# A change to a kernel

A Trainium2 kernel in Tile. Each change is traced through the code before it is run; then its result is given, and at the end why.

## The kernel

This version passes the check below. Parts that the changes do not touch are left out, as marked.

~~~python
from contextlib import ExitStack
import concourse.bass as bass
import concourse.tile as tile
from concourse import mybir
from concourse._compat import with_exitstack
F32 = mybir.dt.float32
BF = mybir.dt.bfloat16
I32 = mybir.dt.int32
AF = mybir.ActivationFunctionType
ALU = mybir.AluOpType
AX = mybir.AxisListType
PSUM = bass.MemoryType.PSUM
DRAM = bass.MemoryType.DRAM
HEADS = 8
DIM = 16
SCALE = 0.25
EPS = 1e-5
SLOPE = 0.1
FAR = 1e30
@with_exitstack
def general_path(ctx: ExitStack, tc: tile.TileContext, x, src, dst, edge_attr,
                              edge_weight, Wq, bq, Wk, bk, Wv, bv, Wo, bo, lam, out):
    nc = tc.nc
    N, F = x.shape
    E = src.shape[0]
    P = 128
    NH = -(-N // P)
    NREST = N - (NH - 1) * P
    NPART, NFIN = 14, 7
    assert F == P and NH % NPART == 0 and NH % NFIN == 0
    J = E // P
    EREST = E - J * P
    B = 4
    assert J % B == 0 and 0 < EREST < P
    C = 16
    SB = P * C
    NS = -(-E // (4 * SB))
    Q = NS * SB
    R = 32
    LOG, ATT, DST = 24, 24, 25
    consts = ctx.enter_context(tc.tile_pool(name="consts", bufs=1))
    dram = ctx.enter_context(tc.tile_pool(name="dram", bufs=1, space=DRAM))
    q_table = dram.tile([NH * P, F], F32, name="q_table")
    ordered = dram.tile([4 * Q, R], F32, name="ordered")
    states = dram.tile([4 * Q, 3 * R], F32, name="states")
    jp = consts.tile([P, P], I32, name="jp")
    nc.gpsimd.iota(jp, pattern=[[1, P]], base=0, channel_multiplier=-1)
    ident = consts.tile([P, P], F32, name="ident")
    nc.vector.tensor_scalar(ident, jp, 0.0, None, op0=ALU.is_equal)
    ident_b = consts.tile([P, P], BF, name="ident_b")
    nc.vector.tensor_copy(ident_b, ident)
    ident_hi = consts.tile([P, P], BF, name="ident_hi")
    nc.vector.tensor_scalar(ident_hi, ident, float(P), None, op0=ALU.mult)
    earlier = consts.tile([P, P], F32, name="earlier")
    nc.vector.tensor_scalar(earlier, jp, 0.0, None, op0=ALU.is_lt)
    later = consts.tile([P, P], F32, name="later")
    nc.vector.tensor_scalar(later, jp, 0.0, None, op0=ALU.is_gt)
    slots = consts.tile([P, P], BF, name="slots")
    nc.gpsimd.iota(slots, pattern=[[1, P]], base=0, channel_multiplier=0,
                   allow_small_or_imprecise_dtypes=True)
    ones = consts.tile([1, P], F32, name="ones")
    nc.vector.memset(ones, 1.0)
    eps = consts.tile([P, 1], F32, name="eps")
    nc.vector.memset(eps, EPS)
    x_sb = consts.tile([P, NH, F], F32, name="x_sb")
    v_sb = consts.tile([P, NH, F], F32, name="v_sb")
    start = consts.tile([P, NH], F32, name="start")
    end = consts.tile([P, NH], F32, name="end")
    degree = consts.tile([P, NH], F32, name="degree")
    def node_rows(t, lo, hi):
        return t[lo * P:hi * P, :].rearrange("(h p) f -> p h f", p=P)
# ... lines 72 to 76 left out
    wqv = consts.tile([P, 2, F], F32, name="wqv")
    wk = consts.tile([P, F], F32, name="wk")
    wo = consts.tile([P, F], F32, name="wo")
    bqv = consts.tile([1, 2, F], F32, name="bqv")
    bk_row = consts.tile([1, B, F], F32, name="bk_row")
    bo_row = consts.tile([1, B, F], F32, name="bo_row")
# ... lines 83 to 87 left out
    with tc.tile_pool(name="wload", bufs=2) as wload, \
            tc.tile_pool(name="wps", bufs=2, space=PSUM) as wps:
        for w, to in ((Wq, wqv[:, 0, :]), (Wv, wqv[:, 1, :]), (Wk, wk), (Wo, wo)):
            w_in = wload.tile([P, F], F32, name="w_in")
            nc.sync.dma_start(w_in, w)
            w_ps = wps.tile([P, F], F32, name="w_ps")
            nc.tensor.transpose(w_ps, w_in, ident)
            nc.scalar.copy(to, w_ps)
    edges = tc.alloc_tile_pool(name="edges", bufs=1)
    def per_edge(t, to):
        nc.sync.dma_start(to[:, :J], t[:J * P].rearrange("(p j) -> p j", p=P))
        nc.sync.dma_start(to[:EREST, J:], t[J * P:].rearrange("(p j) -> p j", j=1))
    src_i = edges.tile([P, J + 1], I32, name="src_i")
    dst_i = edges.tile([P, J + 1], I32, name="dst_i")
    att = edges.tile([P, J + 1], F32, name="att")
    dst_f = edges.tile([P, J + 1], F32, name="dst_f")
    lo_b = edges.tile([P, J + 1], BF, name="lo_b")
    hi_b = edges.tile([P, J + 1], BF, name="hi_b")
    with tc.tile_pool(name="prep", bufs=1) as prep:
        nc.vector.memset(dst_i[:, J:], 0)
        per_edge(dst, dst_i)
        part = prep.tile([P, J + 1], I32, name="part")
# ... lines 110 to 112 left out
        part = prep.tile([P, J + 1], I32, name="part2")
        nc.vector.tensor_single_scalar(part, dst_i, 7, op=ALU.logical_shift_right)
        nc.vector.tensor_copy(hi_b, part)
        per_edge(src, src_i)
        weight = prep.tile([P, J + 1], F32, name="weight")
        nc.vector.memset(weight[:, J:], 1.0)
        per_edge(edge_weight.rearrange("e o -> (e o)"), weight)
        lam_sb = prep.tile([P, 1], F32, name="lam_sb")
        nc.sync.dma_start(lam_sb, lam[None, :].to_broadcast([P, 1]))
        nc.gpsimd.tensor_tensor(att, weight, lam_sb.to_broadcast([P, J + 1]), op=ALU.pow)
        blank = prep.tile([P, C * R], F32, name="blank")
# ... lines 124 to 126 left out
    def one_hots(pool, j, nb, p):
        oh_lo = pool.tile([P, B, P], BF, name="oh_lo")
        oh_hi = pool.tile([P, B, NH], BF, name="oh_hi")
        for b in range(nb):
            nc.vector.tensor_scalar(oh_lo[:p, b, :], slots[:p, :], lo_b[:p, j + b:j + b + 1], None,
                                    op0=ALU.is_equal)
            nc.vector.tensor_scalar(oh_hi[:p, b, :], slots[:p, :NH], hi_b[:p, j + b:j + b + 1], None,
                                    op0=ALU.is_equal)
        return oh_lo, oh_hi
    with tc.tile_pool(name="node", bufs=2) as node, \
            tc.tile_pool(name="node_ps", bufs=2, space=PSUM) as node_ps, \
            tc.tile_pool(name="hist", bufs=4) as hist, \
            tc.tile_pool(name="hist_ps", bufs=1, space=PSUM) as hist_ps:
        for lo in range(0, NH, NPART):
            mean = node.tile([P, NPART, 2], F32, name="mean")
            inv = node.tile([P, NPART, 1], F32, name="inv")
            for i in range(NPART):
                stats = node.tile([P, 6], F32, name="stats", bufs=4)
# ... lines 145 to 148 left out
            q_sb = node.tile([P, NPART, F], F32, name="q_sb")
            for i in range(NPART):
                h = node.tile([P, F], F32, name="h", bufs=3)
                nc.vector.tensor_scalar(h, x_sb[:, lo + i, :], mean[:, i, 0:1], inv[:, i, :],
                                        op0=ALU.subtract, op1=ALU.mult)
                h_ps = node_ps.tile([P, P], F32, name="h_ps")
                nc.tensor.transpose(h_ps, h, ident)
                hT = node.tile([P, P], F32, name="hT", bufs=3)
                nc.scalar.activation(hT, h_ps, AF.Relu)
                qv_ps = node_ps.tile([P, 2, F], F32, name="qv_ps")
                nc.tensor.matmul(qv_ps, ones, bqv, start=True, stop=False)
                nc.tensor.matmul(qv_ps, hT, wqv, start=False, stop=True)
                nc.scalar.copy(q_sb[:, i, :], qv_ps[:, 0, :])
                nc.scalar.copy(v_sb[:, lo + i, :], qv_ps[:, 1, :])
            nc.sync.dma_start(node_rows(q_table, lo, lo + NPART), q_sb)
        counts = hist_ps.tile([P, NH], F32, name="counts")
        for j, nb, p in groups:
# ... lines 166 to 170 left out
        zeros = hist.tile([P, NH], F32, name="zeros", bufs=1)
        nc.vector.memset(zeros, 0.0)
        upto = hist.tile([P, NH], F32, name="upto", bufs=1)
        nc.vector.tensor_tensor_scan(upto, degree, zeros, 0.0, op0=ALU.add, op1=ALU.add)
        before_ps = hist_ps.tile([P, 1], F32, name="before_ps")
        nc.tensor.matmul(before_ps, later, upto[:, NH - 1:NH], start=True, stop=True)
        before = hist.tile([P, 1], F32, name="before", bufs=1)
        nc.vector.tensor_copy(before, before_ps)
        nc.vector.tensor_scalar(end, upto, before, None, op0=ALU.add)
        nc.vector.tensor_sub(start, end, degree)
    def to_rows(pool, at, shape, name):
        p = shape[0]
        a = pool.tile([P] + shape[1:], I32, name=name + "_a")
        b = pool.tile([P] + shape[1:], I32, name=name + "_b")
        c = pool.tile([P] + shape[1:], I32, name=name + "_c")
        nc.vector.tensor_scalar(a[:p], at, P - 1, 4, op0=ALU.bitwise_and, op1=ALU.logical_shift_left)
        nc.vector.tensor_scalar(b[:p], at, 7, C - 1, op0=ALU.logical_shift_right, op1=ALU.bitwise_and)
        nc.vector.tensor_scalar(c[:p], at, 11, 11, op0=ALU.logical_shift_right,
                                op1=ALU.logical_shift_left)
        nc.vector.tensor_tensor(a[:p], a[:p], b[:p], op=ALU.bitwise_or)
        nc.vector.tensor_tensor(a[:p], a[:p], c[:p], op=ALU.bitwise_or)
        return a
    with tc.tile_pool(name="work", bufs=3) as work, \
            tc.tile_pool(name="tables", bufs=3) as tables, \
            tc.tile_pool(name="edge_ps", bufs=1, space=PSUM) as edge_ps:
        whole = edge_attr[:J * P, :].rearrange("(p j) f -> p j f", p=P)
        table = start
        for j, nb, p in groups:
            ea = work.tile([P, B, F], F32, name="ea", bufs=4)
            if j < J:
                nc.sync.dma_start(ea, whole[:, j:j + nb, :])
            else:
                nc.sync.dma_start(ea[:p, 0, :], edge_attr[J * P:, :])
            qq = work.tile([P, B, 2, F], F32, name="qq", bufs=4)
            for b in range(nb):
                for i, idx in ((0, src_i), (1, dst_i)):
                    nc.gpsimd.indirect_dma_start(
                        out=qq[:p, b, i, :], out_offset=None, in_=q_table,
                        in_offset=bass.IndirectOffsetOnAxis(ap=idx[:p, j + b:j + b + 1], axis=0))
            oh_lo, oh_hi = one_hots(work, j, nb, p)
            loT_ps = edge_ps.tile([P, B, P], BF, name="loT_ps")
            added_ps = edge_ps.tile([P, B, NH], F32, name="added_ps")
            same_ps = edge_ps.tile([P, B, P], F32, name="same_ps")
            for b in range(nb):
# ... lines 215 to 217 left out
                nc.tensor.matmul(same_ps[:p, b, :p], lo_b[:p, j + b:j + b + 1].to_broadcast([p, p]),
                                 ident_b[:p, :p], start=True, stop=False)
                nc.tensor.matmul(same_ps[:p, b, :p], hi_b[:p, j + b:j + b + 1].to_broadcast([p, p]),
                                 ident_hi[:p, :p], start=False, stop=True)
            loT = work.tile([P, B, P], F32, name="loT", bufs=2)
            nc.scalar.copy(loT[:, :nb, :p], loT_ps[:, :nb, :p])
            first_ps = edge_ps.tile([P, B, NH], F32, name="first_ps")
            nexts = tables.tile([P, B, NH], F32, name="nexts")
            at = work.tile([P, 2, B], F32, name="at")
            for b in range(nb):
# ... lines 228 to 230 left out
                same = work.tile([P, P], F32, name="same", bufs=2)
# ... lines 232 to 235 left out
            for b in range(nb):
                own = work.tile([P, NH], F32, name="own", bufs=2)
# ... lines 238 to 240 left out
            place = work.tile([P, B], I32, name="place")
            nc.vector.tensor_add(place[:p, :nb], at[:p, 0, :nb], at[:p, 1, :nb])
            row = to_rows(work, place[:p, :nb], [p, nb], "row")
            eT_ps = edge_ps.tile([P, B, P], F32, name="eT_ps", bufs=2)
            for b in range(nb):
                nc.tensor.transpose(eT_ps[:, b, :p], ea[:p, b, :], ident[:p, :p])
            eT = work.tile([P, B, P], F32, name="eT", bufs=2)
            nc.scalar.copy(eT[:, :nb, :p], eT_ps[:, :nb, :p])
            k_ps = edge_ps.tile([P, B, F], F32, name="k_ps", bufs=2)
            nc.tensor.matmul(k_ps[:p, :nb, :], ones[:, :p], bk_row[:, :nb, :], start=True, stop=False)
            for b in range(nb):
                nc.tensor.matmul(k_ps[:p, b, :], eT[:, b, :p], wk, start=False, stop=(b == nb - 1))
            prod = work.tile([P, B, 3, F], F32, name="prod", bufs=2)
            nc.vector.tensor_mul(prod[:p, :nb, 0:2, :], qq[:p, :nb, :, :],
                                 k_ps[:p, :nb, None, :].to_broadcast([p, nb, 2, F]))
            nc.vector.tensor_mul(prod[:p, :nb, 2, :], qq[:p, :nb, 0, :], qq[:p, :nb, 1, :])
            line = work.tile([P, B, R], F32, name="line")
            nc.vector.tensor_reduce(line[:p, :nb, :LOG],
# ... lines 259 to 263 left out
            for b in range(nb):
                put = nc.gpsimd.indirect_dma_start(
                    out=ordered, out_offset=bass.IndirectOffsetOnAxis(ap=row[:p, b:b + 1], axis=0),
                    in_=line[:p, b, :], in_offset=None)
                tc.declare_no_dep(put.ins, group="puts", reason="each edge has a row of its own")
                tc.add_to_no_dep_group("puts", put.ins)
    edges.release()
    W = 512
    NB = W // P
    lists = ordered.rearrange("(g s e c) r -> s e g (c r)", g=4, s=NS, e=P)
    kept = states.rearrange("(g s e c) r -> s e g c r", g=4, s=NS, e=P)
    with tc.tile_pool(name="scan", bufs=2) as scan, \
            tc.tile_pool(name="scan_ps", bufs=2, space=PSUM) as scan_ps, \
            tc.tile_pool(name="back_ps", bufs=2, space=PSUM) as back_ps:
        last_d, last_m, last_den, last_num = None, None, None, None
        for s in range(NS):
            ls = scan.tile([P, 4, C, R], F32, name="ls", bufs=3)
            nc.sync.dma_start(ls.rearrange("p g c r -> p g (c r)"), lists[s])
            for c0 in range(0, C, NB):
                logit = scan.tile([P, NB, 4 * R], F32, name="logit")
                weight = scan.tile([P, NB, 4 * R], F32, name="weight")
                node_id = scan.tile([P, NB, 4 * R], F32, name="node_id")
# ... lines 286 to 289 left out
                l_ps = scan_ps.tile([P, W], F32, name="l_ps")
                a_ps = scan_ps.tile([P, W], F32, name="a_ps")
                d_ps = scan_ps.tile([P, W], F32, name="d_ps")
# ... lines 293 to 297 left out
                d = scan.tile([P, W + 1], F32, name="d")
                m = scan.tile([P, W + 1], F32, name="m")
                if last_d is None:
                    nc.vector.memset(d[:, 0:1], -1.0)
                    nc.vector.memset(m[:, 0:1], 0.0)
                else:
                    nc.scalar.copy(d[:, 0:1], last_d)
                    nc.scalar.copy(m[:, 0:1], last_m)
                nc.scalar.copy(d[:, 1:], d_ps)
                cut = scan.tile([P, W], F32, name="cut")
                nc.vector.tensor_tensor(cut, d[:, 1:], d[:, :W], op=ALU.not_equal)
                far = scan.tile([P, W], F32, name="far")
                nc.scalar.mul(far, cut, -FAR)
                nc.vector.tensor_tensor_scan(m[:, 1:], far, l_ps, m[:, 0:1], op0=ALU.add, op1=ALU.max)
                fall = scan.tile([P, W], F32, name="fall")
                nc.gpsimd.tensor_tensor(fall, m[:, :W], far, op=ALU.add)
                nc.gpsimd.tensor_tensor(fall, fall, m[:, 1:], op=ALU.subtract)
                keep = scan.tile([P, W], F32, name="keep")
                nc.scalar.activation(keep, fall, AF.Exp, scale=SCALE)
                e = scan.tile([P, W], F32, name="e")
                nc.vector.tensor_sub(e, l_ps, m[:, 1:])
                nc.scalar.activation(e, e, AF.Exp, scale=SCALE)
                ew = scan.tile([P, W], F32, name="ew")
                nc.vector.tensor_mul(ew, e, a_ps)
                den = scan.tile([P, W], F32, name="den")
                num = scan.tile([P, W], F32, name="num")
                nc.vector.tensor_tensor_scan(den, keep, e, 0.0 if last_den is None else last_den,
                                             op0=ALU.mult, op1=ALU.add)
                nc.vector.tensor_tensor_scan(num, keep, ew, 0.0 if last_num is None else last_num,
                                             op0=ALU.mult, op1=ALU.add)
                last_d, last_m = d[:, W:], m[:, W:]
                last_den, last_num = den[:, W - 1:], num[:, W - 1:]
                ts = scan.tile([P, 4, NB, 3, R], F32, name="ts", bufs=3)
                for i, t in enumerate((m[:, 1:], den, num)):
                    t_ps = back_ps.tile([P, NB, 4, R], F32, name="t_ps")
# ... lines 333 to 338 left out
    with tc.tile_pool(name="ends", bufs=1) as ends, \
            tc.tile_pool(name="fin", bufs=2) as fin, \
            tc.tile_pool(name="fin_ps", bufs=2, space=PSUM) as fin_ps:
        valid = ends.tile([P, 4, NH], F32, name="valid")
        pen = ends.tile([P, 4, NH], F32, name="pen")
        spot = ends.tile([P, 4, NH], I32, name="spot")
        some = ends.tile([P, NH], F32, name="some")
        nc.vector.tensor_scalar(some, degree, 0.0, None, op0=ALU.is_gt)
        for g in range(4):
            s_g = fin.tile([P, NH], F32, name="s_g")
            e_g = fin.tile([P, NH], F32, name="e_g")
# ... lines 350 to 356 left out
        for lo in range(0, NH, NFIN):
            st = fin.tile([P, NFIN, 4, 3 * R], F32, name="st", bufs=3)
            for i in range(NFIN):
                for g in range(4):
                    nc.gpsimd.indirect_dma_start(
                        out=st[:, i, g, :], out_offset=None, in_=states,
                        in_offset=bass.IndirectOffsetOnAxis(ap=rows[:, g, lo + i:lo + i + 1], axis=0))
            part = slice(lo, lo + NFIN)
            top = fin.tile([P, NFIN, LOG], F32, name="top")
            for g in range(4):
# ... lines 367 to 369 left out
                if g == 0:
                    nc.vector.tensor_copy(top, m_g)
                else:
                    nc.vector.tensor_max(top, top, m_g)
            sums = fin.tile([P, 2, NFIN, LOG], F32, name="sums")
            for g in range(4):
                w_g = fin.tile([P, NFIN, LOG], F32, name="w_g")
                nc.vector.tensor_sub(w_g, st[:, :, g, 0:LOG], top)
                nc.scalar.activation(w_g, w_g, AF.Exp, scale=SCALE)
                for i in range(2):
# ... lines 380 to 382 left out
                    else:
                        t_g = fin.tile([P, NFIN, LOG], F32, name="t_g")
# ... lines 385 to 388 left out
            score = fin.tile([P, NFIN, HEADS], F32, name="score")
# ... lines 390 to 393 left out
            h = fin.tile([P, NFIN, F], F32, name="h")
# ... lines 395 to 398 left out
            y = fin.tile([P, NFIN, F], F32, name="y")
            for i in range(0, NFIN, B):
                nb = min(B, NFIN - i)
                h_ps = fin_ps.tile([P, B, P], F32, name="h_ps")
                for b in range(nb):
                    nc.tensor.transpose(h_ps[:, b, :], h[:, i + b, :], ident)
                hT = fin.tile([P, B, P], F32, name="hT")
                nc.scalar.copy(hT[:, :nb], h_ps[:, :nb])
                o_ps = fin_ps.tile([P, B, F], F32, name="o_ps")
                nc.tensor.matmul(o_ps[:, :nb, :], ones, bo_row[:, :nb, :], start=True, stop=False)
                for b in range(nb):
                    nc.tensor.matmul(o_ps[:, b, :], hT[:, b, :], wo, start=False, stop=(b == nb - 1))
                o = fin.tile([P, B, F], F32, name="o")
                nc.scalar.copy(o[:, :nb], o_ps[:, :nb])
# ... lines 413 to 420 left out
def ordered_path(ctx: ExitStack, tc: tile.TileContext, flag, x, src, dst, edge_attr, edge_weight,
                 Wq, bq, Wk, bk, Wv, bv, Wo, bo, lam, out):
    nc = tc.nc
    N, F = x.shape
    E = src.shape[0]
    P = 128
    NI = -(-N // P)
    NP = P * NI
    BE, JN = 512, 4
    NB = -(-E // BE)
    S = 5
    T = (NB + S - 1) // S
    G = T - 1
    RB = 4
    RW = NB // RB
    RC = RB * BE
    EL = E - (NB - 1) * BE
    assert S * G + 1 == NB and NB % RB == 0 and EL % JN == 0
    W = 42
    K3 = 3 * W
    H3 = 3 * HEADS
    R = S * H3
    NU, CU = NI // 2, 7
    CH = 2 * CU
    UN = 2 * P
    LAST = N // 2 - (NU - 1) * P
    assert NI % 2 == 0 and NU % CU == 0 and N % 2 == 0 and 96 <= LAST < P
    START, RATE, NEAR = round(G * BE * N / E), BE * N // E, 90
    def parts_of(u):
        return [s for s in range(S)
                if (s == 0 or START * s + RATE - NEAR < UN * (u + 1))
                and (s == S - 1 or UN * u < START * (s + 1) + RATE + NEAR)]
    def stored_at(u):
        of = parts_of(u)
        t = -(-(UN * (u + 1) + NEAR - START * of[0]) // RATE)
        return t + 2 if len(of) == 1 and t < T else None
    dram = ctx.enter_context(tc.tile_pool(name="dram", bufs=1, space=DRAM))
    q_table = dram.tile([NP, F], F32, name="q_table")
    q3_table = dram.tile([3 * NP, F], BF, name="q3_table")
    rel_d = dram.tile([NB, BE], BF, name="rel_d")
    ends_d = dram.tile([NB, JN, P], BF, name="ends_d")
    fa_d = dram.tile([NB, 4, BE], BF, name="fa_d")
    sums = [dram.tile([NP, 2 * H3], F32, name=f"sums{i}") for i in range(S)]
    consts = ctx.enter_context(tc.tile_pool(name="consts", bufs=1))
    jp = consts.tile([P, P], I32, name="jp")
    nc.gpsimd.iota(jp, pattern=[[1, P]], base=0, channel_multiplier=-1)
    ident = consts.tile([P, P], F32, name="ident")
    nc.vector.tensor_scalar(ident, jp, 0.0, None, op0=ALU.is_equal)
    third = consts.tile([P, 1], F32, name="third")
    threes = consts.tile([P, W], F32, name="threes")
# ... lines 471 to 474 left out
    before = consts.tile([P, 1], F32, name="before")
    nc.vector.tensor_scalar(before, third, -1.0, None, op0=ALU.mult)
    ones3 = consts.tile([3, P], BF, name="ones3")
    nc.vector.memset(ones3, 1.0)
    spread = consts.tile([4 * S, 2, R], BF, name="spread")
    mine = consts.tile([4 * S, S, H3], F32, name="mine")
# ... lines 481 to 487 left out
    eps = consts.tile([P, 1], F32, name="eps")
    nc.vector.memset(eps, EPS)
    wq, wv, wk, wo = [consts.tile([P, F], F32, name=n) for n in ("wq", "wv", "wk", "wo")]
    b3 = consts.tile([3, 3, F], BF, name="b3")
    bv3, bk3, bo3 = [b3[:, i, None, :].to_broadcast([3, JN, F]) for i in range(3)]
    bq_all = consts.tile([P, F], F32, name="bq_all")
    inv = consts.tile([P, NI], F32, name="inv")
    shift = consts.tile([P, NI], F32, name="shift")
    blank = consts.tile([P, 2 * 2 * H3], F32, name="blank")
    nc.vector.memset(blank, 0.0)
    src_i = consts.tile([P, NB, JN], I32, name="src_i")
    K4 = 1 + S * JN
    shows = consts.tile([K4, JN, S, W], BF, name="shows")
    ends_t = [consts.tile([K4, P], BF, name=f"ends_t{i}") for i in range(2)]
    for to in ends_t:
        nc.vector.memset(to[0:1, :], 1.0)
    bases = consts.tile([1, T, S], I32, name="bases")
    tops = consts.tile([1, T, S], I32, name="tops")
    LOOK, QQ, AHEAD, EA = 9, 11, 6, 7
    edges = ctx.enter_context(ExitStack())
    gath = edges.enter_context(tc.tile_pool(name="gath", bufs=QQ))
    load = edges.enter_context(tc.tile_pool(name="load", bufs=2))
    pinned = {}
    def pin(inst):
        engine = str(inst.ins.engine)
        if engine in pinned:
            tc.add_manual_dep(inst.ins, pinned[engine], mybir.DependencyInfo(
                mybir.DependencyClass.NoSync, mybir.DependencyReason.DATA), reason="in order")
        pinned[engine] = inst.ins.name
        return inst
    def rows_in(to, t, q):
        top, cut = (RW - 1) * RC, 96
        pin(q.dma_start(to[0:cut, :], t[:cut * RC].rearrange("(r c) -> r c", c=RC)))
        pin(q.dma_start(to[cut:RW - 1, :], t[cut * RC:top].rearrange("(r c) -> r c", c=RC)))
        pin(q.dma_start(to[RW - 1:RW, :E - top], t[None, top:E]))
    qqs, st, eas, behind, base_v = {}, {}, {}, {}, {}
    def block_rows(t):
        lo = t if t < G else t - 1
        return lo, slice(0, S * G) if t < G else slice(1, S * G + 1)
    def fetch(t):
        if t >= T:
            return
        at, part = block_rows(t)
        relb = load.tile([K3, S, BE], BF, name="relb")
        pin(nc.sync.dma_start(relb, rel_d[part].rearrange("(s b) e -> s b e", b=G)
                              [None, :, at, :].to_broadcast([K3, S, BE])))
        fa = load.tile([4 * S, BE], BF, name="fa", bufs=4)
        for s in range(S):
            pin(nc.sync.dma_start(fa[4 * s:4 * s + 4], fa_d[s * G + t]))
        _, base_v[t] = nc.values_load_multi_w_load_instructions(
            bases[0:1, t, 0:S], engines=[mybir.EngineType.SP], min_val=0, max_val=N - 1,
            skip_runtime_bounds_check_because="the indices of nodes are below N")
        st[t] = dict(relb=relb, fa=fa)
    def fetch_rows(t):
        if t >= T:
            return
        win = st[t]["win"] = load.tile([K3, S, F], BF, name="win")
        for s in range(S):
            pin(nc.sync.dma_start(win[:, s, :], q3_table[bass.ds(base_v[t][s] * 3, K3), :]))
    def fetch_edges(g):
        if g < S * T:
            ea = load.tile([P, JN * F], F32, name="ea", bufs=EA)
            b0 = (g % S * G + g // S) * BE
            n = min(BE, E - b0)
            if n < BE:
                nc.vector.memset(ea, 0.0)
            pin(nc.sync.dma_start(ea[:n // JN, :],
                                  edge_attr[b0:b0 + n, :].rearrange("(p j) f -> p (j f)", j=JN)))
            eas[g] = ea
    def gather(g):
        if g < S * T:
            qq = gath.tile([P, JN, 2, F], F32, name="qq")
            for j in range(JN):
                rows = pin(nc.gpsimd.indirect_dma_start(
                    out=qq[:, j, 0, :], out_offset=None, in_=q_table,
                    in_offset=bass.IndirectOffsetOnAxis(
                        ap=src_i[:, g % S * G + g // S, j:j + 1], axis=0)))
                if (g - LOOK, j) in behind:
                    tc.add_manual_dep(rows.ins, behind[g - LOOK, j], mybir.DependencyInfo(
                        mybir.DependencyClass.Sync, mybir.DependencyReason.SCHED_ONLY),
                        reason="close behind the products")
            qqs[g] = qq
    def units(t, lo, n, c):
        return t[lo * 2 * P:(lo + n) * 2 * P, :].rearrange("(u p k) c -> p u (k c)", p=P, k=2)
    def nodes_in(to, lo, n, q):
        to = to.rearrange("p (u k) f -> p u (k f)", k=2)
        full = min(lo + n, NU - 1) - lo
        if full < n:
            nc.gpsimd.memset(to[96:, full:, :], 0.0)
            pin(q.dma_start(to[:LAST, full, :],
                            x[(NU - 1) * 2 * P:, :].rearrange("(p k) f -> p (k f)", k=2)))
        pin(q.dma_start(to[:, :full, :], units(x, lo, full, F)))
    with tc.tile_pool(name="prep", bufs=1) as prep, \
            tc.tile_pool(name="node", bufs=2) as node, \
            tc.tile_pool(name="prep_ps", bufs=2, space=PSUM) as prep_ps, \
            tc.tile_pool(name="node_ps", bufs=3, space=PSUM) as node_ps:
        lam_sb = prep.tile([RW, 1], F32, name="lam_sb")
        pin(nc.sync.dma_start(lam_sb, lam[None, :].to_broadcast([RW, 1])))
        w_in = prep.tile([P, 4, F], F32, name="w_in")
        pin(nc.sync.dma_start(w_in[:, 0, :], Wq))
        src_r = prep.tile([RW, RC], I32, name="src_r", tag="step")
        nc.gpsimd.memset(src_r[96:, :], 0)
        weight = prep.tile([RW, RC], F32, name="weight")
        nc.gpsimd.memset(weight[96:, :], 1.0)
        dst_r = prep.tile([RW, RC + 2], I32, name="dst_r")
        nc.gpsimd.memset(dst_r[96:, :], N)
        nc.gpsimd.memset(dst_r[:, 0:1], -1)
        xq = prep.tile([P, NI, F], F32, name="xq")
        LOADS = [0, 2, 4] + list(range(CU, NU + 1, CU))
        for lo, hi in zip(LOADS, LOADS[1:]):
            nodes_in(xq[:, 2 * lo:2 * hi, :], lo, hi - lo, nc.sync)
            if lo == 0:
                pin(nc.sync.dma_start(bq_all, bq[None, :].to_broadcast([P, F])))
        rows_in(src_r, src, nc.sync)
        rows_in(weight, edge_weight.rearrange("e o -> (e o)"), nc.sync)
        rows_in(dst_r[:, 1:RC + 1], dst, nc.sync)
        pin(nc.gpsimd.dma_start(dst_r[1:, 0:1], dst[RC - 1:(RW - 1) * RC:RC, None]))
        pin(nc.gpsimd.dma_start(dst_r[:RW - 1, RC + 1:], dst[RC:(RW - 1) * RC + 1:RC, None]))
        b_row = prep.tile([1, 3, F], F32, name="b_row")
        for i, b in enumerate((bv, bk, bo)):
            pin(nc.sync.dma_start(b_row[:, i, :], b[None, :]))
        due = prep.tile([1, T, S], F32, name="due")
# ... lines 610 to 625 left out
        def show():
            of = prep.tile([K4, JN, S, W], F32, name="of_f", tag="of", bufs=2)
            nc.gpsimd.iota(of, pattern=[[1, JN], [JN, S], [0, W]], base=1, channel_multiplier=-1,
                           allow_small_or_imprecise_dtypes=True)
            nc.vector.tensor_scalar(shows, of, 0.0, -1.0, op0=ALU.is_equal, op1=ALU.mult)
            nc.gpsimd.iota(of[0:1], pattern=[[0, JN], [0, S], [1, W]], base=1, channel_multiplier=0,
                           allow_small_or_imprecise_dtypes=True)
            nc.vector.tensor_copy(shows[0:1], of[0:1])
        show()
        def turn_edges(of, to, which=range(RB)):
            cols = of.rearrange("r (a p j) -> r a j p", a=RB, j=JN)
            for a in which:
                t_ps = prep_ps.tile([P, JN, RW], F32, name="t_ps")
                for j in range(JN):
                    pin(nc.tensor.transpose(t_ps[:, j, :], cols[:, a, j, :], ident[:RW, :RW]))
                pin(nc.vector.tensor_copy(to[:, a:NB:RB, :], t_ps.rearrange("p j r -> p r j")))
# ... lines 642 to 645 left out
        def fa_out(c, of):
            pin(nc.sync.dma_start(fa_d.rearrange("(r a) c e -> c r a e", a=RB)[c],
                                  of.rearrange("r (a e) -> r a e", a=RB)))
        def of_tile():
            return prep.tile([P, RC], BF, name="of", bufs=2)[:RW]
        def edges_0():
            pin(nc.gpsimd.tensor_copy(src_f, src_r))
            got["weights"] = [of_tile(), of_tile()]
            for of in got["weights"]:
                pin(nc.gpsimd.tensor_copy(of, weight))
                pin(nc.gpsimd.tensor_sub(weight, weight, of))
            pin(nc.gpsimd.tensor_copy(dst_f, dst_r))
        def edges_1():
            turn_edges(src_f, src_i)
            step = got["step"] = prep.tile([RW, RC + 1], F32, name="step", tag="step")
            pin(nc.gpsimd.tensor_sub(step, dst_f[:, 1:], dst_f[:, :RC + 1]))
        def edges_2():
            for c, of in enumerate(got["weights"]):
                fa_out(c + 1, of)
            of = of_tile()
            pin(nc.gpsimd.tensor_copy(of, weight))
            fa_out(3, of)
        def edges_3():
            of = got["cuts"] = of_tile()
            pin(nc.gpsimd.tensor_scalar(of, got["step"][:, :RC], 0.0, -FAR, op0=ALU.is_gt, op1=ALU.mult))
            base_c = prep.tile([RW, RB], F32, name="base_c")
            pin(nc.vector.tensor_copy(base_c, dst_f[:, 1:RC + 1:BE]))
            for a in range(RB):
                part = rel[:, a * BE:(a + 1) * BE]
                pin(nc.vector.tensor_scalar(part, part, base_c[:, a:a + 1], 1.0, op0=ALU.subtract,
                                            op1=ALU.add))
            rel_b = got["rel_b"] = of_tile().rearrange("r (a e) -> r a e", a=RB)
            pin(nc.gpsimd.tensor_copy(rel_b.rearrange("r a (j p) -> r a j p", j=JN),
                                      rel.rearrange("r (a p j) -> r a j p", a=RB, j=JN)))
        def edges_4():
            fa_out(0, got["cuts"])
            pin(nc.sync.dma_start(rel_d.rearrange("(r a) e -> r a e", a=RB), got["rel_b"]))
        def edges_5(i):
            step = got["step"]
            last = step[:, 1:]
            if i == 0:
                bad = got["bad"] = prep.tile([RW, 1], F32, name="bad")
# ... lines 688 to 696 left out
        def turn_w(i, to):
            w_ps = prep_ps.tile([P, F], F32, name="t_ps")
            pin(nc.tensor.transpose(w_ps, w_in[:, i, :], ident))
            pin(nc.scalar.copy(to, w_ps))
        def turn_ws():
            for i, to in ((1, wv), (2, wk), (3, wo)):
                turn_w(i, to)
        def biases():
            terms = prep.tile([1, 3, 3, F], BF, name="terms", tag="terms")
            rest = prep.tile([1, 3, F], F32, name="rest")
            pin(nc.vector.tensor_copy(terms[:, 0], b_row))
            pin(nc.vector.tensor_sub(rest, b_row, terms[:, 0]))
            pin(nc.vector.tensor_copy(terms[:, 1], rest))
            pin(nc.vector.tensor_sub(terms[:, 2], rest, terms[:, 1]))
            for i in range(3):
                pin(nc.sync.dma_start(b3[i:i + 1], terms[:, i]))
        def statistics(lo, hi):
            n = hi - lo
            stats = node.tile([P, CH, 6], F32, name="stats", bufs=1)[:, :n]
            for i in range(n):
                pin(nc.vector.bn_stats(stats[:, i, :], xq[:, lo + i, :]))
            sums3 = node.tile([P, 3, CH], F32, name="sums3", bufs=4)[:, :, :n]
# ... lines 719 to 726 left out
        def scale(lo, hi, total, sq):
            of = inv[:, lo:hi]
            pin(nc.scalar.activation(of, sq, AF.Sqrt, bias=eps, scale=1.0 / F))
            pin(nc.vector.reciprocal(of, of))
            pin(nc.vector.scalar_tensor_tensor(shift[:, lo:hi], total, -0.5, of, op0=ALU.mult,
                                               op1=ALU.mult))
        GN = -(-NI // JN)
        hTs = {}
        def tiles_of(g):
            return range(g * JN, min(NI, (g + 1) * JN))
        def rectify(g):
            for i in tiles_of(g):
                pin(nc.scalar.activation(xq[:, i, :], xq[:, i, :], AF.Relu, bias=shift[:, i:i + 1],
                                         scale=inv[:, i:i + 1]))
        def turn_h(g):
            n = len(tiles_of(g))
            h_ps = node_ps.tile([P, JN, P], F32, name="h_ps")
            for b, i in enumerate(tiles_of(g)):
                pin(nc.tensor.transpose(h_ps[:, b, :], xq[:, i, :], ident))
            hT = hTs[g] = node.tile([P, JN, P], F32, name="hT", bufs=2)
            pin(nc.scalar.copy(hT[:, :n], h_ps[:, :n]))
        def nodes_q(g):
            n = len(tiles_of(g))
            q_ps = node_ps.tile([P, JN, F], F32, name="q_ps")
            for b in range(n):
                pin(nc.tensor.matmul(q_ps[:, b, :], hTs[g][:, b, :], wq, start=(b == 0),
                                     stop=(b == n - 1)))
            q = xq[:, g * JN:g * JN + n, :]
            pin(nc.vector.tensor_add(q, q_ps[:, :n], bq_all[:, None, :].to_broadcast([P, n, F])))
            pin(nc.sync.dma_start(units(q_table, g * 2, n // 2, F),
                                  q.rearrange("p (u k) f -> p u (k f)", k=2)))
            del hTs[g]
        q3s = {}
        def terms_q(g):
            if g < GN:
                n = len(tiles_of(g))
                q = xq[:, g * JN:g * JN + n, :]
                q3 = node.tile([P, JN, 3, F], BF, name="q3", bufs=4)
# ... lines 765 to 781 left out
        def measure(upto):
            while parts and parts[0][0] < (upto + 1) * JN:
                measured.append(statistics(*parts.pop(0)))
        def ready(upto):
            while measured and measured[0][0] < (upto + 1) * JN:
                scale(*measured.pop(0))
# ... lines 788 to 812 left out
        found = prep.tile([1, 7], F32, name="found")
        bad_ps = prep_ps.tile([1, P], F32, name="t_ps")
# ... lines 815 to 817 left out
        base_f = prep.tile([1, T, S], F32, name="base_f", tag="terms")
# ... lines 819 to 824 left out
        halo = prep.tile([1, 8], F32, name="halo")
# ... lines 826 to 839 left out
    fin = ctx.enter_context(tc.tile_pool(name="fin", bufs=2))
    def unit_in(to, u):
        to = to.rearrange("p k f -> p (k f)")
        if u < NU - 1:
            pin(nc.sync.dma_start(to, units(x, u, 1, F)[:, 0, :]))
        else:
            pin(nc.gpsimd.memset(to[96:, :], 0.0))
            pin(nc.sync.dma_start(to[:LAST, :],
                                  x[u * UN:, :].rearrange("(p k) f -> p (k f)", k=2)))
    class Nodes:
        def __init__(self, of):
            self.of = of
            self.n = 2 * len(of)
            self.h = self.hT = None
        def load_x(self, to=None):
            self.x = fin.tile([P, JN, F], F32, name="x_in", bufs=5) if to is None else to
            for i, u in enumerate(self.of):
                unit_in(self.x[:, 2 * i:2 * i + 2, :], u)
        def load_sums(self, to=None, more=None):
            self.ab = fin.tile([P, JN, 2 * H3], F32, name="ab", bufs=3) if to is None else to
            self.more = []
            for i, u in enumerate(self.of):
                both = slice(2 * i, 2 * i + 2)
                of = parts_of(u)
                pin(nc.sync.dma_start(self.ab[:, both, :], units(sums[of[0]], u, 1, 2 * H3)
                                      [:, 0, :].rearrange("p (k c) -> p k c", k=2)))
                if len(of) > 1:
                    pin(nc.scalar.dma_start(more[:, both, :], units(sums[of[1]], u, 1, 2 * H3)
                                            [:, 0, :].rearrange("p (k c) -> p k c", k=2)))
                    self.more.append((self.ab[:, both, :], more[:, both, :]))
        def normalize(self, lo, hi):
            if lo == 0 and self.h is None:
                self.h = fin.tile([P, JN, F], F32, name="h", bufs=4)
            for b in range(lo, min(hi, self.n)):
                n = 2 * self.of[b // 2] + b % 2
                pin(nc.scalar.activation(self.h[:, b, :], self.x[:, b, :], AF.Relu,
                                         bias=shift[:, n:n + 1], scale=inv[:, n:n + 1]))
        def add_sums(self):
            for ab, more in self.more:
                pin(nc.gpsimd.tensor_add(ab, ab, more))
        def scores(self):
            n = self.n
            den, num = self.ab[:, :n, 0:H3], self.ab[:, :n, H3:]
            pin(nc.vector.tensor_scalar(den, den, 1e-30, None, op0=ALU.max))
            pin(nc.vector.reciprocal(den, den))
            pin(nc.vector.tensor_mul(num, num, den))
            score = self.score = fin.tile([P, JN, HEADS], F32, name="score")
            pin(nc.vector.tensor_add(score[:, :n], num[:, :, 0:HEADS], num[:, :, HEADS:2 * HEADS]))
            pin(nc.vector.tensor_add(score[:, :n], score[:, :n], num[:, :, 2 * HEADS:]))
        def turn(self, to):
            for b in range(self.n):
                pin(nc.tensor.transpose(to[:, b, :], self.h[:, b, :], ident))
            if self.hT is None:
                self.hT = fin.tile([P, JN, P], F32, name="hT")
            pin(nc.scalar.copy(self.hT[:, :self.n], to[:, :self.n]))
        def product(self, to, bias, w):
            pin(nc.tensor.matmul(to[:, :self.n, :], ones3, bias[:, :self.n, :], start=True, stop=False))
            for b in range(self.n):
                pin(nc.tensor.matmul(to[:, b, :], self.hT[:, b, :], w, start=False,
                                     stop=(b == self.n - 1)))
        def project_v(self, to):
            self.held = to
            self.product(to, bv3, wv)
        def weigh(self, to):
            pin(nc.vector.tensor_mul(
                self.h[:, :self.n, :].rearrange("p n (h d) -> p (n h) d", d=DIM),
                to[:, :self.n, :].rearrange("p n (h d) -> p (n h) d", d=DIM),
                self.score[:, :self.n, :].rearrange("p n h -> p (n h)")[:, :, None]
                .to_broadcast([P, self.n * HEADS, DIM])))
        def project_o(self, to):
            n = self.n
            self.product(to, bo3, wo)
            o = self.h[:, :n]
            self.held = to
            pin(nc.scalar.activation(o, to[:, :n], AF.Copy, scale=SLOPE))
        def add_x(self, engine):
            n, to = self.n, self.held
            o, y = self.h[:, :n], self.x[:, :n]
            pin(nc.vector.tensor_max(o, o, to[:, :n]))
            pin(engine.tensor_add(y, o, y))
        def store(self):
            for i, u in enumerate(self.of):
                y = self.x[:, 2 * i:2 * i + 2, :].rearrange("p k f -> p (k f)")
                if u < NU - 1:
                    pin(nc.sync.dma_start(units(out, u, 1, F)[:, 0, :], y))
                else:
                    pin(nc.sync.dma_start(out[u * UN:, :].rearrange("(p k) f -> p (k f)", k=2),
                                          y[:LAST, :]))
# ... lines 928 to 933 left out
    with tc.tile_pool(name="work", bufs=2) as work, \
            tc.tile_pool(name="scan", bufs=2) as scan, \
            tc.tile_pool(name="ps", bufs=1, space=PSUM) as ps:
        ks, eTs, qds, ohs, lTs = {}, {}, {}, {}, {}
        end = S * T
        def one_hots(g):
            if g < end:
                oh = ohs[g] = work.tile([K3, BE], BF, name="oh", bufs=5)
                d = st[g // S]["relb"][:, g % S, :]
                pin(nc.scalar.activation(d, d, AF.Abs, bias=before[:K3]))
                pin(nc.scalar.activation(oh, d, AF.Relu, bias=1.0, scale=-1.0))
        def turn(g):
            eT_ps = ps.tile([P, JN, P], F32, name="eT_ps", bufs=1)
            for j in range(JN):
                pin(nc.tensor.transpose(eT_ps[:, j, :], eas[g][:, j * F:(j + 1) * F], ident))
            eT = work.tile([P, JN, P], F32, name="eT", bufs=3)
            pin(nc.scalar.copy(eT, eT_ps))
            eTs[g] = eT
            del eas[g]
        def project(g):
            k_ps = ps.tile([P, JN, F], F32, name="k_ps", bufs=2)
            pin(nc.tensor.matmul(k_ps, ones3, bk3, start=True, stop=False))
            for j in range(JN):
                pin(nc.tensor.matmul(k_ps[:, j, :], eTs[g][:, j, :], wk, start=False,
                                     stop=(j == JN - 1)))
            ks[g] = k_ps
            del eTs[g]
        def spread_q(g):
            s, d = g % S, st[g // S]
            qd_ps = ps.tile([P, JN, F], F32, name="qd_ps", bufs=2)
            for j in range(JN):
                pin(nc.tensor.matmul(qd_ps[:, j, :], ohs[g][:, j * P:(j + 1) * P],
                                     d["win"][:, s, :], start=(j == 0), stop=(j == JN - 1)))
            pin(nc.scalar.copy(qqs[g][:, :, 1, :], qd_ps))
            qds[g] = qd_ps
            del ohs[g]
        def logits(g):
            s, t = g % S, g // S
            if s == 0:
                lTs[t] = scan.tile([P, JN, S, H3], F32, name="lT")
            prod = work.tile([P, JN, 3, F], F32, name="prod")
            pin(nc.vector.tensor_mul(prod[:, :, 2, :], qqs[g][:, :, 0, :], qds[g]))
            pin(nc.vector.tensor_mul(prod[:, :, 0:2, :], qqs[g],
                                     ks[g][:, :, None, :].to_broadcast([P, JN, 2, F])))
            pin(nc.vector.tensor_reduce(lTs[t][:, :, s, :],
                                        prod.rearrange("p j i (h d) -> p j (i h) d", d=DIM), AX.X,
                                        ALU.add))
            del ks[g], qds[g], qqs[g]
        last = {}
        def small(shape, name):
            return ps.tile(shape, F32, name=name, tag="small", bufs=3)
        def turn_logits(t):
# ... lines 986 to 989 left out
            l = scan.tile([R, BE + 1], F32, name="l")
            if t == 0:
                nc.vector.memset(l[:, 0:1], 0.0)
            else:
                pin(nc.scalar.copy(l[:, 0:1], last["l"]))
            pin(nc.scalar.copy(l[:, 1:].rearrange("r (p j) -> r j p", j=JN), l_ps))
# ... lines 996 to 1000 left out
        def scan_max(t):
            d = st[t]
            u = scan.tile([R, BE], F32, name="u")
            pin(nc.vector.tensor_tensor_scan(u, d["l"][:, :BE], d["far"], last.get("u", -FAR),
                                             op0=ALU.max, op1=ALU.add))
            gap = scan.tile([R, BE], F32, name="gap")
            pin(nc.vector.tensor_sub(gap, u, d["l"][:, 1:]))
            last["u"] = u[:, BE - 1:]
            d["gap"] = gap
        def powers(t):
            d = st[t]
            up = scan.tile([R, BE], F32, name="up")
            down = scan.tile([R, BE], F32, name="down")
# ... lines 1014 to 1022 left out
        def scan_sums(t):
            d = st[t]
            ew = scan.tile([R, BE], F32, name="ew")
            pin(nc.vector.tensor_mul(ew, d["e"], d["att"]))
            d["nd"] = []
            for i, of in enumerate((d["e"], ew)):
                to = scan.tile([R, BE], F32, name=f"sum{i}")
                pin(nc.vector.tensor_tensor_scan(to, d["keep"], of, last.get(i, 0.0), op0=ALU.mult,
                                                 op1=ALU.add))
                last[i] = to[:, BE - 1:]
                d["nd"].append(to)
        def select(t):
            at, part = block_rows(t)
            ends = ends_t[t % 2]
            pin(nc.sync.dma_start(ends[1:, :], ends_d[part].rearrange("(s b) j p -> s b j p", b=G)
                                  [:, at, :, :]))
        def show_ends(t):
            sel = st[t]["sel"] = work.tile([P, JN, S, W], F32, name="sel")
            for i in range(0, JN, 2):
                d = small([P, 2, S, W], "d_ps")
                pin(nc.tensor.matmul(d.rearrange("p j s w -> p (j s w)"), ends_t[t % 2],
                                     shows[:, i:i + 2].rearrange("k j s w -> k (j s w)"),
                                     start=True, stop=True))
                pin(nc.scalar.activation(sel[:, i:i + 2], d, AF.Abs))
            pin(nc.scalar.activation(sel, sel, AF.Relu, bias=1.0, scale=-1.0))
        def turn_sums(t):
            d = st[t]
            back = work.tile([P, JN, S, 2, H3], F32, name="back")
            for i in range(2):
                b_ps = small([P, JN, R], "b_ps")
                for j in range(JN):
                    pin(nc.tensor.transpose(b_ps[:, j, :], d["nd"][i][:, j:BE:JN], ident[:R, :R]))
                pin(nc.scalar.copy(back[:, :, :, i, :], b_ps.rearrange("p j (s c) -> p j s c", s=S)))
            d["back"] = back
        trios = [(0, (0, 1, 2)), (S - 3, (1, 2))]
        def to_rows(t):
            d = st[t]
            w_ps = small([3 * W, 2, 3, 2 * H3], "w_ps")
            for i, (lo, _) in enumerate(trios):
                for j in range(JN):
                    pin(nc.tensor.matmul(w_ps[:, i].rearrange("p s c -> p (s c)"),
                                         d["sel"][:, j, lo:lo + 3, :].rearrange("p s w -> p (s w)"),
                                         d["back"][:, j, lo:lo + 3].rearrange("p s i c -> p (s i c)"),
                                         start=(i == 0 and j == 0), stop=(i == 1 and j == JN - 1)))
            rows = work.tile([3 * W, 2, 3, 2 * H3], F32, name="rows")
            pin(nc.scalar.copy(rows, w_ps))
            d["rows"] = rows
        def put_rows(t):
            for i, (lo, own) in enumerate(trios):
                for k in own:
                    if lo + k == 0 or t > 0:
                        pin(nc.sync.dma_start(sums[lo + k][bass.ds(base_v[t][lo + k], W), :],
                                              st[t]["rows"][k * W:(k + 1) * W, i, k, :]))
            del st[t], base_v[t]
        def later(f, t):
            if 0 <= t < T:
                f(t)
        def nodes_before(t, s):
            new, old = pairs.get(t - t % 2), pairs.get(t - t % 2 - 2)
            if new and t % 2 == 1 and s == 4:
                new.project_v(small([P, JN, F], "node_ps"))
            if old and t % 2 == 0 and s == 4:
                old.project_o(small([P, JN, F], "node_ps"))
        def nodes_between(t, s):
# ... lines 1087 to 1099 left out
            if new and not even and s == 4:
                new.weigh(new.held)
            if old and even and s == (1 if t < T else 2):
                old.turn(small([P, JN, P], "node_ps"))
            if old and even and s == 4:
# ... lines 1105 to 1110 left out
        def spare():
            return gath.tile([P, JN, 2, F], F32, name="qq").rearrange("p j i f -> p (j i f)")
        def halves():
            return spare().rearrange("p (i j f) -> i p j f", i=2, j=JN)
        def begin_rest(at):
# ... lines 1116 to 1119 left out
            for r, (of, begin) in enumerate(zip(rest, starts)):
# ... lines 1121 to 1123 left out
                if at == begin + 2:
                    of.normalize(0, 4)
                if at == (begin + 3 if r < 4 else LOOK + 3):
                    of.hT = late[r]
                    of.turn(small([P, JN, P], "node_ps"))
                if at == LOOK + (3, 4, 7, 7, 7)[r]:
                    of.held = ps.tile([P, JN, F], F32, name=holds[r], bufs=1 if r == 0 else 2)
# ... lines 1131 to 1142 left out
        for g in range(end + 2 * S):
# ... lines 1144 to 1167 left out
            elif s == 3:
# ... lines 1169 to 1171 left out
                fetch_rows(t + 2)
            else:
                later(show_ends, t - 1)
                later(put_rows, t - 2)
# ... lines 1176 to 1199 left out
def kernel_body(ctx: ExitStack, tc: tile.TileContext, x, src, dst, edge_attr,
                              edge_weight, Wq, bq, Wk, bk, Wv, bv, Wo, bo, lam, out):
    nc = tc.nc
    given = (x, src, dst, edge_attr, edge_weight, Wq, bq, Wk, bk, Wv, bv, Wo, bo, lam, out)
    flags = ctx.enter_context(tc.tile_pool(name="flags", bufs=1))
    flag = flags.tile([1, 1], I32, name="flag")
    ordered_path(tc, flag, *given)
    other = nc.values_load(flag[0:1, 0:1], min_val=0, max_val=1)
    with tc.If(other != 0):
        general_path(tc, *given)
_INS = ['x', 'src', 'dst', 'edge_attr_128', 'edge_weight1', 'L0_gnn_Wq', 'L0_gnn_bq', 'L0_gnn_Wk',
        'L0_gnn_bk', 'L0_gnn_Wv', 'L0_gnn_bv', 'L0_gnn_Wo', 'L0_gnn_bo', 'L0_gnn_lam']
_OUTS = [((12500, 128), 'float32')]
def kernel(**inputs):
# ... lines 1214 to 1217 left out
    from concourse.bass_utils import run_bass_kernel_spmd as _run
    nc = _bacc.Bacc("TRN2", target_bir_lowering=False, num_devices=1)
    arrays, args = {}, []
    for name in _INS:
        a = _np.ascontiguousarray(inputs[name])
        arrays[f"in_{name}_dram"] = a
        args.append(nc.dram_tensor(f"in_{name}_dram", a.shape, _mybir.dt.from_np(a.dtype), kind="ExternalInput").ap())
    for i, (shape, dtype) in enumerate(_OUTS):
        dt = _mybir.dt.from_np(_np.dtype(dtype))
        args.append(nc.dram_tensor(f"out_{i}_dram", shape, dt, kind="ExternalOutput").ap())
# ... lines 1228 to 1233 left out
~~~

## The check

Each version is built for the chip and then run in the instruction-level simulator with its race detector on. The run must end, and the outputs must be finite and agree with the reference within bounds. A version can fail by a data race, a semaphore race, a deadlock, NaN or inf, wrong values, a read of memory that it has not written, or a refusal by the build. The simulator fills memory that was never written with NaN and refuses most reads of bytes that still belong to an earlier tile. Tile gives a tile its slot at its first write; tiles of one tag take their slots in the order in which the code first writes them, while other ready work may be reordered; a deadlock over slots is found when the kernel is built. The race detector takes semaphore waits and drains, with what follows from them, as order. Queue order serves between TensorE's matmuls and transposes, except in the row-tile case below; on another engine it does not order a compute instruction's write after an earlier compute instruction's read, whatever the distance. It also counts as data races, when nothing orders them, two engines on one PSUM bank and 32-partition quadrant, reads included; two matmuls from different row tiles of one tiling mode into one bank and quadrant; and two Pool instructions in which different Q7 cores both read or both write the same 16 partitions, the cores being counted from each operand's start partition. A wait on an engine's compute instruction covers its earlier compute instructions. Most reads of SBUF or PSUM bytes last written under another tensor's name are refused, padding included.

## Change 1, to the kernel above

~~~diff
--- before.py
+++ after.py
@@ -557,11 +557,15 @@
     def gather(g):
         if g < S * T:
             qq = gath.tile([P, JN, 2, F], F32, name="qq")
+            n = P if g < S * T - 1 else EL // JN
+            if n < P:
+                pin(nc.vector.memset(qq, 0.0))
+            skips = dict(bounds_check=NP - 1, oob_is_err=False) if g >= S * T // 2 else {}
             for j in range(JN):
                 rows = pin(nc.gpsimd.indirect_dma_start(
-                    out=qq[:, j, 0, :], out_offset=None, in_=q_table,
+                    out=qq[:n, j, 0, :], out_offset=None, in_=q_table,
                     in_offset=bass.IndirectOffsetOnAxis(
-                        ap=src_i[:, g % S * G + g // S, j:j + 1], axis=0)))
+                        ap=src_i[:n, g % S * G + g // S, j:j + 1], axis=0), **skips))
                 if (g - LOOK, j) in behind:
                     tc.add_manual_dep(rows.ins, behind[g - LOOK, j], mybir.DependencyInfo(
                         mybir.DependencyClass.Sync, mybir.DependencyReason.SCHED_ONLY),
~~~

### Trace

1. Hunk contents, all inside `gather(g)` of `ordered_path`.
   - `n` is P for every block except `g == S * T - 1`, where it is `EL // JN`.
   - For `n < P`, a pinned Vector memset of the whole `qq` tile (tag `qq`, pool `gath`, 11 slots).
   - `skips` adds `bounds_check=NP - 1, oob_is_err=False` for `g >= S * T // 2`.
   - The destination and the index operand shrink to `[:n]`; the `behind` edges stay.

2. Which block is g = S*T-1? With T = G+1, g = 5G+4, so g%S = 4 and g//S = G. The block is 4*G + G = 5G = NB-1 by `assert S * G + 1 == NB`. `EL = E - (NB - 1) * BE` is exactly that block's edge count. E is not printed. The value 212500 fits every assert: NB 416, G 83, T 84, EL 20, n 5, last g 419. It serves as the example below.

3. Do the real edges of that block lie in the first n partitions? `fetch_edges` views the rows as `"(p j) f -> p (j f)", j=JN` and loads `ea[:n // JN, :]` with n = 20, hence partitions 0 to 4, all four j. `turn_edges` uses `"r (a p j) -> r a j p"`, the same edge = 4p+j order. Edges 0 to 19 are partitions 0 to 4, and `assert EL % JN == 0` leaves no partial partition. No real edge loses its row.

4. Who writes `qq[5:, j, 0, :]` before it is read? `logits` reads `qqs[g][:, :, 0, :]` and then all of `qqs[g]`, 128 partitions. Half 0 of partitions 5 to 127 now comes only from `nc.vector.memset(qq, 0.0)`, under the same tile name. Half 1 comes from `nc.scalar.copy(qqs[g][:, :, 1, :], qd_ps)`, all partitions. Everything is written.

5. Order of overlapping writes: memset (Vector), gather (Pool-issued DMA) on partitions 0 to 4, Scalar copy on half 1. All follow the memset in code and overlap it in one tile, so Tile records write-after-write edges across engines and emits the semaphores. The later Vector reads depend on both writers. Could a zero land over a gathered row? Not with that edge. The slot's earlier user, block 408, was read by `tensor_mul` on Vector; the release depends on all accessors, DMA and Scalar writers included, so the reuse is tracked too.

6. Do zeros in padding change values? Previously the padding gathered row 0, since `src_r` is memset to 0 from partition 96 and then partly overwritten. Now two of three products are zero, and the third is k from bias times the window row: finite. `dst_r` padding is N, a different node from the last real one, and padding follows the real edges in scan order. The cut of -1e30 at a change of destination separates it. The scans run forward, so sums at real ends are unaffected. The lines of `powers` and `edges_5` are partly left out; what is printed shows no route from a padding logit to a real end.

7. Do the bounds skip anything? The index addresses rows of `q_table`, shape [NP, F], NP = 128*98 = 12544. The limit is 12543, the last row. Source nodes are below N = 12500. For g from 210 to 419 no descriptor is skipped, so no destination row stays unwritten. Taking the limit as inclusive or exclusive makes no difference, as 12499 is below both. The axis-0 index counts rows, not elements. No skip occurs.

8. Operand legality: the partition slices start at 0; the index is int32 `[5, 1]` against a `[5, 128]` destination. An indirect DMA from Pool is SWDGE, which the Trainium skill's DMA page assigns to indirect copies. Five partitions cost only engine spread. The memset is fp32 in SBUF.

9. Can the pinned memset block Vector? It needs the slot of block 408 (419-11), freed after `logits(408)` on Vector. If `logits(408)` came later in code than `gather(419)`, the pin chain would put it behind the memset and close a cycle. Before the change, Pool alone waited. The main-loop lines with the calls are left out. The constants `LOOK, QQ = 9, 11` suggest gather(i+9) in trip i, needing block i-2; logits at lag 0 or 1 would have finished it in the previous trip. `(g - LOOK, j) in behind` points to the same trip distance. In the example that is trip 410, with block 408 two trips old. No printed line shows a cycle; this remains a residual risk. The `behind` edges still target earlier instructions only.

10. The spare `qq` tiles of `begin_rest` are still taken after the gathers in tag order; the tile count is unchanged and no space is added.

11. Weighing: partition coverage, row limit, write order and finiteness all close. The riskiest access is the read of `qq[5:, :, 0, :]`, closed by the full-tile memset. The slot wait on Vector is the only open point, and the constants speak for it being satisfied. The forecast is a pass.

Verdict before the run: it passes the check (chance of passing: 80 in 100).

### Result

The version passed the check. It also gave the right result on a Trainium2 chip.

## Why change 1 passed

A near version read memory that it had not written, or went out of bounds:

~~~text
RuntimeError: Attempt to read data for sbuf tensor qq_26553 (id: 3510) accessed memory that's potentially conflicting with
  - qq_25872 (line 559, id: 3419)
~~~

From that version to this one:

~~~diff
--- before.py
+++ after.py
@@ -559,4 +559,6 @@
             qq = gath.tile([P, JN, 2, F], F32, name="qq")
             n = P if g < S * T - 1 else EL // JN
+            if n < P:
+                pin(nc.vector.memset(qq, 0.0))
             skips = dict(bounds_check=NP - 1, oob_is_err=False) if g >= S * T // 2 else {}
             for j in range(JN):
~~~

The change narrows the gather of the last block only. `n = P if g < S * T - 1 else EL // JN` sends rows to `qq[:n, j, 0, :]`, while `logits` still reads `qqs[g][:, :, 0, :]` and all of `qqs[g]` over every partition. The `qq` tag has `bufs=QQ` (11) slots, so the last tile lies on bytes an earlier `qq` tile used. Half 1 is written by `nc.scalar.copy(qqs[g][:, :, 1, :], qd_ps)`; half 0 above partition n has only `pin(nc.vector.memset(qq, 0.0))`.

The near version lacks just that line and its `if n < P:`. Its message says a read of `qq_26553` meets bytes of `qq_25872`, a tile of the `qq` family. The reading instruction is not named; likely it is the first `tensor_mul` in `logits`. The rule, that most reads of bytes of an earlier tile are refused, comes from the check's text, and the message shows it for this read.

The narrowing loses no real edge: `fetch_edges` fills `ea[:n // JN, :]` of its own edge count EL, and `turn_edges` uses the same `(a p j)` order. The bound `NP - 1` is the last row of `q_table`, and source nodes are below N, so no row is skipped and left unwritten. The memset comes before the gathers in code and overlaps them, so Tile orders the two writes.

The trace in hindsight. The forecast was right. Step 4 decided it: it found the full-partition reads and named the memset as the only writer of half 0 above n. Steps 2, 3 and 7 recount correctly: for the example E, NB 416, G 83, T 84, EL 20, n 5, half point 210, limit 12543. Step 9 inferred the place of `logits(408)` from `LOOK, QQ = 9, 11`, since the main-loop lines are left out; the pass settles that the pinned memset closes no slot cycle. Step 10, "still taken after the gathers", and the naming of block 408 in step 5 rest on left-out calls of `spare`. Step 6 rested partly on `powers` and `edges_5`; the right values settle that the padding logits do no harm.

To carry over. When a gather into a rotating tile is cut to fewer partitions while its readers still take all of them, find the line that writes the remaining partitions of that same tile before the first read. Check too that a bounds limit skips no row the readers need.
